# A change to a kernel

A Trainium2 kernel in raw Bass. Each change is traced through the code before it is run; then its result is given, and at the end why.

## The inputs

The reference program's inputs, by name, type and shape:

~~~text
dense_ctx: float32 [512, 16]
ids: int32 [512, 50]
tbl_0: float32 [1250, 300]
tbl_1: float32 [12500, 300]
tbl_2: float32 [1250, 300]
tbl_3: float32 [1250, 300]
tbl_4: float32 [1000, 300]
tbl_5: float32 [1000, 300]
tbl_6: float32 [1250, 300]
tbl_7: float32 [12500, 300]
tbl_8: float32 [12500, 300]
tbl_9: float32 [1250, 300]
tbl_10: float32 [1000, 300]
tbl_11: float32 [1250, 300]
tbl_12: float32 [12500, 300]
tbl_13: float32 [1000, 300]
tbl_14: float32 [1250, 300]
tbl_15: float32 [1250, 300]
tbl_16: float32 [1250, 300]
tbl_17: float32 [1250, 300]
tbl_18: float32 [1250, 300]
tbl_19: float32 [12500, 300]
tbl_20: float32 [1000, 300]
tbl_21: float32 [1000, 300]
tbl_22: float32 [1250, 300]
tbl_23: float32 [1250, 300]
tbl_24: float32 [1000, 300]
tbl_25: float32 [1000, 300]
tbl_26: float32 [1250, 300]
tbl_27: float32 [12500, 300]
tbl_28: float32 [1250, 300]
tbl_29: float32 [1000, 300]
tbl_30: float32 [1000, 300]
tbl_31: float32 [1000, 300]
tbl_32: float32 [1000, 300]
tbl_33: float32 [1000, 300]
tbl_34: float32 [1250, 300]
tbl_35: float32 [1000, 300]
tbl_36: float32 [1000, 300]
tbl_37: float32 [1250, 300]
tbl_38: float32 [1000, 300]
tbl_39: float32 [1250, 300]
tbl_40: float32 [1000, 300]
tbl_41: float32 [1000, 300]
tbl_42: float32 [1000, 300]
tbl_43: float32 [1250, 300]
tbl_44: float32 [1250, 300]
tbl_45: float32 [1250, 300]
tbl_46: float32 [1000, 300]
tbl_47: float32 [1000, 300]
tbl_48: float32 [1000, 300]
tbl_49: float32 [1000, 300]
r_label_embedding: float32 [512, 200, 300]
W_top1: float32 [216, 512]
b_top1: float32 [512]
W_top2: float32 [512, 256]
b_top2: float32 [256]
W_top3: float32 [256, 1]
L0_rec_w1: float32 [300, 8]
L0_rec_b1: float32 [8]
L0_rec_w2: float32 [8, 1]
L0_rec_w3: float32 [300, 8]
L0_rec_b3: float32 [8]
L0_rec_w4: float32 [8, 1]
L0_rec_w5: float32 [600, 300]
L0_rec_b5: float32 [300]
L0_rec_w6: float32 [300, 300]
L0_rec_b6: float32 [300]
L0_rec_w7: float32 [44850, 300]
L0_rec_b7: float32 [300]
L0_rec_w8: float32 [600, 300]
L0_rec_b8: float32 [300]
L0_rec_v: float32 [300, 4]
~~~

## The kernel

This version passes the check below. Lines that stand in the diff are not repeated here, as marked.

~~~python
from contextlib import ExitStack
import numpy as np
# ... lines 3 to 8 stand in the diff
AX = mybir.AxisListType
P = 128
B, F, E, K = 512, 50, 300, 200
T = 8
C = 4
BT = B // P
EC, ECH = 3, E // 3
CTX, H1, H2 = 16, 512, 256
KZ = K // 2
PAD = float(np.float32(-2 ** 32 + 1))
PAIRS = E * (E - 1) // 2
DG, TP = 5, 125
TR = DG * E // TP
ROUNDS = -(-PAIRS // (DG * E))
LAST = PAIRS - (ROUNDS - 1) * DG * E
# ... lines 24 to 39 stand in the diff
    return i, (i + d) % E, q < PAIRS
def build(nc, a, out):
    with ExitStack() as ctx:
        def sb(name, shape, dt=F32):
            return ctx.enter_context(nc.sbuf_tensor(name, shape, dt))
        def pb(name, shape):
# ... lines 46 to 78 stand in the diff
        ones = sb("ones", [1, P])
        z = sb("z", [P, K])
        o8 = sb("o8", [P, E])
        ids = sb("ids", [P, BT, F], I32)
        sa = sb("sa", [P, 2, F])
        es = sb("es", [P, 2, F])
        pr = sb("pr", [P, 2, 2, F])
        absum = sb("absum", [P, F])
        padded = sb("padded", [P, F], I32)
        padrow = sb("padrow", [P, F])
# ... lines 89 to 115 stand in the diff
        s_wsc = sem("score_weights_ready")
        s_g = sem("g_ready")
        s_gp = sem("g_product_ready")
        s_jf = sem("junk_free")
        s_ajf = sem("act_junk_free")
        s_df = sem("diag_free")
        s_sc = sem("scores_ready")
        s_e1 = sem("score_exp_ready")
        s_ab = sem("abs_ready")
        s_ms = sem("mask_steps")
        s_mx = sem("max_ready")
        s_p = sem("softmax_exp_ready")
# ... lines 128 to 141 stand in the diff
        s_o8 = sem("o8_summed")
        s_o8t = sem("o8_taken")
        s_lu = sem("labels_used")
        s_z = sem("z_ready")
        s_zt = sem("z_taken")
        s_ml = sem("tower_products")
        s_mle = sem("tower_evacuated")
        s_out = sem("out_written")
# ... lines 150 to 178 stand in the diff
            sp.dma_start(ctxT, a["ctxT"]).then_inc(s_top, 16)
            sp.dma_start(wt2, a["wt2"].rearrange("(c p) n -> p c n", p=P)).then_inc(s_top, 16)
# ... lines 181 to 196 stand in the diff
        @block.gpsimd
        def _(pool):
            pool.memset(ident[:, :], 0.0).then_inc(s_ident, 1)
            pool.memset(ones[:, :], 1.0).then_inc(s_ident, 1)
            pool.wait_ge(s_ident, 2)
            pool.affine_select(out=ident[:, :], in_=ident[:, :], compare_op=ALU.not_equal, fill=1.0, base=0,
# ... lines 203 to 216 stand in the diff
            dve.wait_ge(s_v, 32)
            dve.tensor_tensor(vi, vi, vj, ALU.mult).then_inc(s_gp, 1)
            dve.wait_ge(s_gp, 1)
            dve.tensor_reduce(g[:, :], vi, AX.X, ALU.add).then_inc(s_g, 1)
            dve.wait_ge(s_wsp, 1)
# ... lines 222 to 239 stand in the diff
                dve.wait_ge(s_e1, 2 * (t + 1))
                for s in range(2):
                    dve.copy_predicated(es[:, s, :], padded[:, :], padrow[:, :]).then_inc(s_ms, 1)
                dve.wait_ge(s_ms, 4 * t + 3)
                dve.tensor_reduce(nmax[:, :], es[:, :, :], AX.X, ALU.max).then_inc(s_ms, 1)
                dve.wait_ge(s_ms, 4 * t + 4)
# ... lines 246 to 309 stand in the diff
                    act.activation(es[:, s, :], sa[:, s, :], ACT.Exp, bias=wsc[:, s, E:E + 1]).then_inc(s_e1, 1)
                act.wait_ge(s_mx, t + 1)
# ... lines 312 to 382 stand in the diff
                    ins = act.activation(h1T[:, m, :], xp[:, 1, m * P:(m + 1) * P], ACT.Relu, bias=bt1[:, m:m + 1])
                ins.then_inc(s_mle, 1)
                act.wait_ge(s_ml, 4 * t + 3)
                for m in range(2):
                    ins = act.activation(h2T[:, m, :], xp[:, 2, m * P:(m + 1) * P], ACT.Relu, bias=bt2[:, m:m + 1])
# ... lines 388 to 393 stand in the diff
                chain(t + 1)
                tower(t)
            tower(BT - 1)
        @block.tensor
        def _(pe):
            pe.wait_ge(s_pre, 32)
            for n in range(2):
                ins = pe.matmul(acc[:, n, 0:E + 1], w12[:, n, :], wsw[:, n, :], start=True, stop=True)
            ins.then_inc(s_wsp, 1)
            pe.wait_ge(s_ident, 3)
            pe.wait_ge(s_wa, 16 * 7)
# ... lines 405 to 500 stand in the diff
                pe.wait_ge(s_ml, 4 * t + 1)
                pe.nop().then_inc(s_zt, 1)
                pe.wait_ge(s_mle, 4 * t + 1)
                pe.wait_ge(s_top, 16 * 7)
                for m in range(4):
                    ms = slice(m * P, (m + 1) * P)
                    for c in range(2):
                        pe.matmul(xp[:, 1, ms], wt1[:, c, ms], zT[:, c, :], start=c == 0, stop=False)
                    ins = pe.matmul(xp[:, 1, ms], wt1c[:, ms], ctxT[:, bass.ds(t * P, P)], start=False, stop=True)
                ins.then_inc(s_ml, 1)
                pe.wait_ge(s_mle, 4 * t + 2)
                for m in range(2):
                    for c in range(4):
                        ins = pe.matmul(xp[:, 2, m * P:(m + 1) * P], wt2[:, c, m * P:(m + 1) * P], h1T[:, c, :],
                                        start=c == 0, stop=c == 3)
                ins.then_inc(s_ml, 1)
                pe.wait_ge(s_mle, 4 * t + 3)
                for c in range(2):
                    ins = pe.matmul(xp[0:1, 0, 0:P], wt3[:, c:c + 1], h2T[:, c, :], start=c == 0, stop=c == 1)
                ins.then_inc(s_ml, 1)
                pe.wait_ge(s_mle, 4 * t + 4)
            chain(0)
            with pe.Fori(0, BT - 1) as t:
                chain(t + 1)
                tower(t)
            tower(BT - 1)
def layout(inputs):
    f = {k: np.ascontiguousarray(v) for k, v in inputs.items()}
    i, j, there = pair_order()
    lo, hi = np.minimum(i, j), np.maximum(i, j)
    row = np.where(there, lo * (2 * E - 1 - lo) // 2 + hi - lo - 1, PAIRS)
    grid = np.full((ROUNDS, TR, P), PAIRS)
# ... lines 533 to 539 stand in the diff
        at[:, :, 0:TP] = np.where(there, n, E).reshape(ROUNDS, TR, TP)
        d[name] = np.ascontiguousarray(v[at.reshape(ROUNDS * TR, P).T])
    d["ids"] = f["ids"]
    d["w13"] = np.stack([np.concatenate([f[f"L0_rec_w{n}"].T, f[f"L0_rec_b{n}"][:, None]], 1) for n in (1, 3)], 1)
    d["w24"] = np.stack([np.repeat(f[f"L0_rec_w{n}"], P, 1) for n in (2, 4)], 1)
    for n in (5, 6, 8):
# ... lines 546 to 552 stand in the diff
    d["bt2"] = np.ascontiguousarray(f["b_top2"].reshape(2, P).T)
    d["ctxT"] = np.ascontiguousarray(f["dense_ctx"].T)
    return {k: np.ascontiguousarray(x) for k, x in d.items()}
def kernel(**inputs):
    import concourse.bacc as bacc
    from concourse.bass_utils import run_bass_kernel_spmd
    nc = bacc.Bacc("TRN2", target_bir_lowering=False, num_devices=1)
    arrays = layout({k: np.asarray(v) for k, v in inputs.items()})
    aps = {k: nc.dram_tensor(f"in_{k}", v.shape, mybir.dt.from_np(v.dtype), kind="ExternalInput").ap()
           for k, v in arrays.items()}
    out = nc.dram_tensor("out_y", (B, 1), F32, kind="ExternalOutput").ap()
    build(nc, aps, out)
    r = run_bass_kernel_spmd(nc, [{f"in_{k}": v for k, v in arrays.items()}], core_ids=[0])
    return r.results[0]["out_y"]
~~~

## The check

Each version is built for the chip and then run in the instruction-level simulator with its race detector on. The run must end, and the outputs must be finite and agree with the reference within bounds. A version can fail by a data race, a semaphore race, a deadlock, NaN or inf, wrong values, a read of memory that it has not written, or a refusal by the build. The simulator fills memory that was never written with NaN and refuses most reads of bytes that still belong to an earlier tile.

## Change 1, to the kernel above

~~~diff
--- before.py
+++ after.py
@@ -3,6 +3,7 @@
 import concourse.bass as bass
 from concourse import mybir
 F32 = mybir.dt.float32
+F32R = mybir.dt.float32r
 I32 = mybir.dt.int32
 ALU = mybir.AluOpType
 ACT = mybir.ActivationFunctionType
@@ -24,16 +25,18 @@
 TLAST = -(-LAST // TP)
 PLAST = LAST - (TLAST - 1) * TP
 HW = E + E // 2
+TH = TR // 2
 GF = 10
 FG = F // GF
-DR = 10
-JR, AJR = 4, 2
+GR = 8
+DR = 5
+JR = 2
 XB = 3
-CR = 4
+CR = 3
 LK = 10
-LR = 10
+LR = 8
 LC = K // LK
-assert TR % XB == 0 and TR % CR == 0 and LC == 2 * LR and LR * LK * E == 2 * F * E
+assert TR % XB == 0 and TR % CR == 0 and (2 * LC) % LR == 0 and LK == GF and GF == 2 * DR and DR * 2 % JR == 0
 def pair_order():
     q = np.arange(ROUNDS * DG * E)
     i, d = q % E, q // E + 1
@@ -46,33 +49,47 @@
             return ctx.enter_context(nc.psum_tensor(name, shape, F32))
         def sem(name):
             return ctx.enter_context(nc.semaphore(name))
-        stream = sb("stream", [P, 2, F * E])
-        x = stream
-        lab = stream[:, :, :].rearrange("p s (r n) -> p (s r) n", r=LR // 2)
-        w7 = sb("w7", [P, 2, TR * E])
-        junk = w7[:, 1, 0:JR * E].rearrange("p (r e) -> p r e", r=JR)
-        ajunk = w7[:, 1, 4 * E:(4 + AJR) * E].rearrange("p (r e) -> p r e", r=AJR)
-        q_sb = w7[:, 1, 6 * E:8 * E].rearrange("p (a e) -> p a e", a=2)
-        qT = w7[0:ECH, 1, 8 * E:8 * E + 2 * EC * P].rearrange("p (c b) -> p c b", c=2 * EC)
+        stream = sb("stream", [P, GR, GF * E])
+        vi, vj = (stream[:, FG, n * ROUNDS * TR * C:(n + 1) * ROUNDS * TR * C]
+                  .rearrange("p (n c) -> p n c", c=C) for n in range(2))
+        raw = sb("raw", [P, 2, TH * E])
+        w7h = sb("w7h", [P, 2, TH * E], F32R)
+        w7l = sb("w7l", [P, 2, TH * E], F32R)
+        q_sb = raw[:, 1, 0:2 * E].rearrange("p (a e) -> p a e", a=2)
+        f6s = q_sb[:, 0, :]
+        qT = raw[0:ECH, 1, 2 * E:2 * E + 2 * EC * P].rearrange("p (c b) -> p c b", c=2 * EC)
+        hT, f6T = qT[:, 0:EC, :], qT[:, EC:2 * EC, :]
+        w12 = raw[0:T, 1, 0:2 * P].rearrange("p (a n) -> p a n", a=2)
+        wsw = raw[0:T, 1, 2 * P:2 * P + 2 * (E + 1)].rearrange("p (a n) -> p a n", a=2)
         cross = sb("cross", [P, BT, DG * E])
         flat = cross[:, :, :].rearrange("p t n -> p (t n)")
-        diag = flat[:, 0:DR * 2 * P].rearrange("p (r a n) -> p r a n", r=DR, a=2)
-        o = DR * 2 * P
-        wsc = flat[:, o:o + 2 * (E + 1)].rearrange("p (a n) -> p a n", a=2)
-        vi, vj = (stream[:, 1, n * ROUNDS * TR * C:(n + 1) * ROUNDS * TR * C]
-                  .rearrange("p (n c) -> p n c", c=C) for n in range(2))
-        wt1 = flat[0:KZ, 0:2 * H1].rearrange("p (c n) -> p c n", c=2)
-        wt1c = flat[0:CTX, 2 * H1:3 * H1]
-        ctxT = flat[0:CTX, 3 * H1:3 * H1 + B]
-        wt2 = flat[:, 4 * H1:4 * H1 + 4 * H2].rearrange("p (c n) -> p c n", c=4)
-        wt3 = flat[:, 4 * H1 + 4 * H2:4 * H1 + 4 * H2 + 2]
-        bt1 = flat[:, 4 * H1 + 4 * H2 + 2:4 * H1 + 4 * H2 + 6]
-        bt2 = flat[:, 4 * H1 + 4 * H2 + 6:4 * H1 + 4 * H2 + 8]
-        crossT = sb("crossT", [P, CR, B])
-        w5 = crossT[0:ECH, :, :].rearrange("p r b -> p (r b)")[:, 0:2 * EC * E].rearrange("p (c e) -> p c e", c=2 * EC)
-        w6 = sb("w6", [ECH, EC, E])
+        taken = [0]
+        def part(n):
+            taken[0] += n
+            assert taken[0] <= BT * DG * E
+            return slice(taken[0] - n, taken[0])
+        diag = flat[:, part(DR * 2 * P)].rearrange("p (r a n) -> p r a n", r=DR, a=2)
+        wsc = flat[:, part(2 * (E + 1))].rearrange("p (a n) -> p a n", a=2)
+        junk = flat[:, part(JR * E)].rearrange("p (r e) -> p r e", r=JR)
+        w5 = flat[0:ECH, part(2 * EC * E)].rearrange("p (c e) -> p c e", c=2 * EC)
+        w6 = flat[0:ECH, part(EC * E)].rearrange("p (c e) -> p c e", c=EC)
+        taken[0] = 0
+        wt1 = flat[0:KZ, part(2 * H1)].rearrange("p (c n) -> p c n", c=2)
+        wt1c = flat[0:CTX, part(H1)]
+        ctxT = flat[0:CTX, part(B)]
+        wt2 = flat[:, part(4 * H2)].rearrange("p (c n) -> p c n", c=4)
+        wt3, bt1, bt2 = flat[:, part(2)], flat[:, part(4)], flat[:, part(2)]
+        f7s = flat[:, part(E)]
+        f7T = flat[0:ECH, part(EC * P)].rearrange("p (c b) -> p c b", c=EC)
+        zT = flat[0:KZ, part(2 * P)].rearrange("p (c b) -> p c b", c=2)
+        h1T = flat[:, part(4 * P)].rearrange("p (c b) -> p c b", c=4)
+        h2T = flat[:, part(2 * P)].rearrange("p (c b) -> p c b", c=2)
+        y_sb = flat[0:1, part(B)]
+        crossTh = sb("crossTh", [P, CR, B], F32R)
+        crossTl = sb("crossTl", [P, CR, B], F32R)
         w8 = sb("w8", [ECH, 2 * EC, E])
         hh = sb("hh", [P, BT, HW])
+        o6 = sb("o6", [P, BT, E])
         g = sb("g", [P, ROUNDS * TR])
         ident = sb("ident", [P, P])
         brow = sb("brow", [1, 4, E])
@@ -89,27 +106,19 @@
         nmax = sb("nmax", [P, 2])
         psum_ = sb("psum_", [P, 2])
         rden = sb("rden", [P, 2, 2])
-        wf = w7[:, 0, :]
-        hcur, f7s, f6s = wf[:, 0:E], wf[:, E:2 * E], wf[:, 2 * E:3 * E]
-        hT, f7T, f6T = (wf[0:ECH, 3 * E + n * EC * P:3 * E + (n + 1) * EC * P]
-                        .rearrange("p (c b) -> p c b", c=EC) for n in range(3))
-        wg = w7[:, 1, :]
-        zT = wg[0:KZ, 0:2 * P].rearrange("p (c b) -> p c b", c=2)
-        h1T = wg[:, 2 * P:6 * P].rearrange("p (c b) -> p c b", c=4)
-        h2T = wg[:, 6 * P:8 * P].rearrange("p (c b) -> p c b", c=2)
-        y_sb = wg[0:1, 8 * P:8 * P + B]
-        w12 = w7[0:T, 1, 6 * E:6 * E + 2 * P].rearrange("p (a n) -> p a n", a=2)
-        wsw = w7[0:T, 1, 6 * E + 2 * P:6 * E + 2 * P + 2 * (E + 1)].rearrange("p (a n) -> p a n", a=2)
         acc = pb("acc", [P, BT, 512])
         xp = pb("xp", [P, XB, 512])
         po8 = pb("po8", [P, 512])
+        ajunk = po8[:, 0:E]
         s_ids = sem("ids_loaded")
         s_pre = sem("pool_weights_loaded")
         s_v = sem("v_loaded")
         s_wa = sem("w5_w6_w8_loaded")
         s_top = sem("top_weights_loaded")
-        s_gat = [[sem(f"gathered_{s}_{n}") for n in range(FG)] for s in range(2)]
-        s_w7 = [sem(f"w7_loaded_{s}") for s in range(2)]
+        s_gat = [sem(f"gathered_{n}") for n in range(GR)]
+        s_raw = [sem(f"w7_loaded_{s}") for s in range(2)]
+        s_wh = sem("w7_high_ready")
+        s_wl = sem("w7_low_ready")
         s_lab = [sem(f"labels_loaded_{s}") for s in range(LR)]
         s_ident = sem("ident_ready")
         s_wsp = sem("score_weights_summed")
@@ -128,14 +137,12 @@
         s_rd = sem("rden_ready")
         s_d = [sem("diag1_ready"), sem("diag2_ready")]
         s_pool = sem("pools_summed")
-        s_qe = sem("q_evacuated")
-        s_qt = sem("q_transposed")
-        s_qte = sem("qT_evacuated")
-        s_h = sem("h_summed")
-        s_he = sem("h_evacuated")
+        s_te = sem("tail_evacuated")
+        s_tp = sem("tail_products")
         s_cr = sem("cross_ready")
         s_xt = sem("cross_transposed")
-        s_ce = sem("crossT_ready")
+        s_ch_ = sem("crossT_high_ready")
+        s_cl = sem("crossT_low_ready")
         s_cf = sem("crossT_free")
         s_ch = sem("chain_products")
         s_che = sem("chain_evacuated")
@@ -150,29 +157,34 @@
         block = ctx.enter_context(nc.Block())
         def scored(t):
             return 2 * F * t
+        def group(t, n):
+            n = FG * t + n
+            return n % GR, 16 * GF * (n // GR + 1)
+        STEPS = 7
+        CHUNKS = BT * LC
         @block.sync
         def _(sp):
             sp.dma_start(ids[:, :, :], a["ids"].rearrange("(t p) f -> p t f", p=P)).then_inc(s_ids, 16)
-            sp.dma_start(w12[:, :, :], a["w24"]).then_inc(s_pre, 16)
-            sp.dma_start(wsw[:, :, :], a["w13"]).then_inc(s_pre, 16)
+            sp.dma_start(w12, a["w24"]).then_inc(s_pre, 16)
+            sp.dma_start(wsw, a["w13"]).then_inc(s_pre, 16)
             sp.dma_start(vi, a["vi"]).then_inc(s_v, 16)
             sp.dma_start(vj, a["vj"]).then_inc(s_v, 16)
             sp.dma_start(w5, a["w5"].rearrange("(c p) e -> p c e", p=ECH)).then_inc(s_wa, 16)
-            sp.dma_start(w6[:, :, :], a["w6"].rearrange("(c p) e -> p c e", p=ECH)).then_inc(s_wa, 16)
+            sp.dma_start(w6, a["w6"].rearrange("(c p) e -> p c e", p=ECH)).then_inc(s_wa, 16)
             sp.dma_start(w8[:, :, :], a["w8"].rearrange("(c p) e -> p c e", p=ECH)).then_inc(s_wa, 16)
             for n, name in enumerate(("b5", "b6", "b7", "b8")):
                 sp.dma_start(brow[0:1, n, :], a[name].rearrange("(o e) -> o e", o=1)).then_inc(s_wa, 16)
-            sp.dma_start(w7[:, 0, :], a["w7"][0]).then_inc(s_w7[0], 16)
-            sp.wait_ge(s_he, BT)
-            sp.dma_start(w7[:, 1, :], a["w7"][1]).then_inc(s_w7[1], 16)
-            lab_d = a["lab"].rearrange("(t p) (h s n) -> t h s p n", p=P, h=2, s=LR)
+            sp.dma_start(raw[:, 0, :], a["w7"][0, 0]).then_inc(s_raw[0], 16)
+            sp.wait_ge(s_pool, BT)
             for s in range(LR):
-                sp.dma_start(lab[:, s, :], lab_d[0, 0, s]).then_inc(s_lab[s], 16)
-            with sp.Fori(1, ROUNDS // 2) as r:
+                sp.dma_start(stream[:, s, :], a["lab"][s]).then_inc(s_lab[s], 16)
+            sp.wait_ge(s_te, STEPS * BT)
+            sp.dma_start(raw[:, 1, :], a["w7"][0, 1]).then_inc(s_raw[1], 16)
+            with sp.Fori(1, ROUNDS) as r:
                 for s in range(2):
-                    sp.wait_ge(s_cf, TR * (2 * r + s - 1) + CR)
-                    sp.dma_start(w7[:, s, :], a["w7"][bass.ds(2 * r + s, 1), :, :].rearrange("r p n -> (r p) n"))\
-                      .then_inc(s_w7[s], 16)
+                    sp.wait_ge(s_wl, 2 * r + s - 1)
+                    sp.dma_start(raw[:, s, :], a["w7"][bass.ds(r, 1), s, :, :].rearrange("r p n -> (r p) n"))\
+                      .then_inc(s_raw[s], 16)
             sp.wait_ge(s_xt, TR * (ROUNDS - 1) + TLAST)
             sp.dma_start(wt1, a["wt1"][0:K, :].rearrange("(c p) n -> p c n", p=KZ)).then_inc(s_top, 16)
             sp.dma_start(wt1c, a["wt1"][K:K + CTX, :]).then_inc(s_top, 16)
@@ -181,16 +193,11 @@
             sp.dma_start(wt3, a["wt3"]).then_inc(s_top, 16)
             sp.dma_start(bt1, a["bt1"]).then_inc(s_top, 16)
             sp.dma_start(bt2, a["bt2"]).then_inc(s_top, 16)
-            def load_labels(t, half):
+            with sp.Fori(1, CHUNKS // LR) as r:
                 for s in range(LR):
-                    sp.wait_ge(s_lu, LR * (2 * t + half - 1) + s + 1)
-                    src = lab_d[t, half, s] if isinstance(t, int) else \
-                        lab_d[bass.ds(t, 1), half, s].rearrange("t p n -> (t p) n")
-                    sp.dma_start(lab[:, s, :], src).then_inc(s_lab[s], 16)
-            with sp.Fori(0, BT - 1) as t:
-                load_labels(t, 1)
-                load_labels(t + 1, 0)
-            load_labels(BT - 1, 1)
+                    sp.wait_ge(s_lu, LR * (r - 1) + s + 1)
+                    sp.dma_start(stream[:, s, :], a["lab"][bass.ds(LR * r + s, 1), :, :].rearrange("c p n -> (c p) n"))\
+                      .then_inc(s_lab[s], 16)
             sp.wait_ge(s_mle, 4 * BT)
             sp.dma_start(out.rearrange("b o -> o b"), y_sb).then_inc(s_out, 16)
             sp.wait_ge(s_out, 16)
@@ -203,14 +210,22 @@
                                pattern=[[-1, P]], channel_multiplier=1).then_inc(s_ident, 1)
             pool.wait_ge(s_ids, 16)
             for t in range(BT):
-                if t == 1:
-                    pool.wait_ge(s_g, 1)
                 for f in range(F):
-                    if t >= 2 and f % GF == 0:
-                        pool.wait_ge(s_df, F * (t - 2) + f + GF + DR)
-                    pool.indirect_dma_start(x[:, t % 2, f * E:(f + 1) * E], None, a[f"tbl_{f}"],
-                                            bass.IndirectOffsetOnAxis(ids[:, t, f:f + 1], 0))\
-                        .then_inc(s_gat[t % 2][f // GF], 16)
+                    slot, _ = group(t, f // GF)
+                    if f % GF == 0:
+                        n = FG * t + f // GF
+                        if n == FG:
+                            pool.wait_ge(s_g, 1)
+                        if n >= GR:
+                            pool.wait_ge(s_df, GF * (n - GR + 1) + DR)
+                    at = f % GF * E
+                    pool.indirect_dma_start(stream[:, slot, at:at + E], None, a[f"tbl_{f}"],
+                                            bass.IndirectOffsetOnAxis(ids[:, t, f:f + 1], 0)).then_inc(s_gat[slot], 16)
+            with pool.Fori(0, ROUNDS) as r:
+                for s in range(2):
+                    pool.wait_ge(s_wh, 2 * r + s + 1)
+                    pool.tensor_tensor(w7l[:, s, :], raw[:, s, :], w7h[:, s, :].bitcast(F32), ALU.subtract)\
+                        .then_inc(s_wl, 1)
         @block.vector
         def _(dve):
             dve.memset(padrow[:, :], PAD).then_inc(s_jf, JR)
@@ -222,18 +237,15 @@
             for n in range(2):
                 dve.tensor_copy(wsc[:, n, :], acc[:, n, 0:E + 1]).then_inc(s_wsc, 1)
             dve.wait_ge(s_wsc, 2)
-            def score(t, n, j):
+            def score(t, grp, i, j):
+                slot, _ = group(t, grp)
+                f = DR * i + j
                 for s in range(2):
-                    m = 2 * j + s
-                    dve.wait_ge(s_jf, scored(t) + 2 * (n - j) + m + 1)
-                    dve.scalar_tensor_tensor(junk[:, m % JR, :], x[:, t % 2, bass.ds(n * E, E)], 1.0,
+                    dve.wait_ge(s_jf, scored(t) + 2 * (GF * grp + f) + s + 1)
+                    dve.scalar_tensor_tensor(junk[:, s, :], stream[:, slot, bass.ds(f * E, E)], 1.0,
                                              wsc[:, s, 0:E], ALU.mult, ALU.mult,
-                                             accum_out=sa[:, s, bass.ds(n, 1)]).then_inc(s_jf, 1)
-            def gathered(t):
-                for grp in range(FG):
-                    dve.wait_ge(s_gat[t % 2][grp], 16 * GF * (t // 2 + 1))
+                                             accum_out=sa[:, s, bass.ds(GF * grp + f, 1)]).then_inc(s_jf, 1)
             def softmax(t):
-                dve.wait_ge(s_jf, scored(t + 1) + JR)
                 dve.wait_ge(s_ab, t + 1)
                 dve.tensor_scalar(padded[:, :], absum[:, :], 0.0, None, ALU.is_equal).then_inc(s_ms, 1)
                 dve.wait_ge(s_ms, 4 * t + 1)
@@ -246,64 +258,77 @@
                 dve.tensor_scalar(nmax[:, :], nmax[:, :], -1.0, None, ALU.mult).then_inc(s_mx, 1)
                 dve.wait_ge(s_p, 2 * (t + 1))
                 dve.reciprocal(rden[:, t % 2, :], psum_[:, :]).then_inc(s_rd, 1)
-            gathered(0)
-            with dve.Fori(0, FG) as grp:
-                for j in range(GF):
-                    score(0, GF * grp + j, j)
-            softmax(0)
-            dve.wait_ge(s_ident, 3)
-            for t in range(BT):
-                if t + 1 < BT:
-                    gathered(t + 1)
-                    dve.wait_ge(s_e1, 2 * (t + 1))
-                with dve.Fori(0, FG) as grp:
-                    for j in range(GF):
-                        n = GF * grp + j
-                        dve.wait_ge(s_df, F * t + n + 1)
-                        dve.tensor_scalar(diag[:, j, 0, :], ident[:, :], pr[:, t % 2, 0, bass.ds(n, 1)], None,
-                                          ALU.mult).then_inc(s_d[0], 1)
-                        if t + 1 < BT:
-                            score(t + 1, n, j)
+            for t in range(-1, BT):
+                for grp in range(FG):
+                    if t + 1 < BT:
+                        slot, count = group(t + 1, grp)
+                        dve.wait_ge(s_gat[slot], count)
+                    if t < 0:
+                        with dve.Fori(0, 2) as i:
+                            for j in range(DR):
+                                score(0, grp, i, j)
+                        continue
+                    if t == 0:
+                        dve.wait_ge(s_ident, 3)
+                    with dve.Fori(0, 2) as i:
+                        for j in range(DR):
+                            f = GF * grp + DR * i + j
+                            dve.wait_ge(s_df, F * t + f + 1)
+                            dve.tensor_scalar(diag[:, j, 0, :], ident[:, :], pr[:, t % 2, 0, bass.ds(f, 1)], None,
+                                              ALU.mult).then_inc(s_d[0], 1)
+                            if t + 1 < BT:
+                                score(t + 1, grp, i, j)
                 if t + 1 < BT:
                     softmax(t + 1)
-            dve.wait_ge(s_he, BT)
-            def products(r, after):
-                for d in range(DG):
-                    if after:
-                        last = min((E * (d + 1) - 1) // TP, TR - 1)
-                        dve.wait_ge(s_xt, TR * (r - 1) + last + 1)
-                    dve.tensor_tensor(cross[:, :, d * E:(d + 1) * E], hh[:, :, 0:E],
-                                      hh[:, :, bass.ds(DG * r + d + 1, E)], ALU.mult).then_inc(s_cr, 1)
-            products(0, False)
-            with dve.Fori(1, ROUNDS) as r:
-                products(r, True)
-            with dve.Fori(0, BT) as t:
-                dve.wait_ge(s_o8, t + 1)
-                dve.wait_ge(s_zt, t + 1)
-                dve.tensor_copy(o8[:, :], po8[:, 0:E]).then_inc(s_o8t, 1)
-                dve.wait_ge(s_o8t, t + 1)
-                for c in range(LC):
-                    dve.wait_ge(s_lab[c % LR], 16 * (2 * t + c // LR + 1))
+            def product(r, d):
+                dve.tensor_tensor(cross[:, :, d * E:(d + 1) * E], hh[:, :, 0:E],
+                                  hh[:, :, bass.ds(DG * r + d + 1, E)], ALU.mult).then_inc(s_cr, 1)
+            def low(r, k, rows):
+                n = TR * r + k
+                dve.wait_ge(s_ch_, n + 1)
+                dve.scalar_tensor_tensor(crossTl[0:rows, k % CR, :], xp[0:rows, k % XB, :], g[0:rows, bass.ds(n, 1)],
+                                         crossTh[0:rows, k % CR, :].bitcast(F32), ALU.mult, ALU.subtract)\
+                   .then_inc(s_cl, 1)
+            def round_(r, tiles, rows_last, more):
+                for k in range(tiles):
+                    low(r, k, TP if k + 1 < tiles else rows_last)
+                    for d in range(DG):
+                        if more and k == min((E * (d + 1) - 1) // TP, TR - 1):
+                            dve.wait_ge(s_xt, TR * r + k + 1)
+                            product(r + 1, d)
+            dve.wait_ge(s_tp, (STEPS - 1) * (BT - 1) + 4)
+            for d in range(DG):
+                product(0, d)
+            with dve.Fori(0, ROUNDS - 1) as r:
+                round_(r, TR, TP, True)
+            round_(ROUNDS - 1, TLAST, PLAST, False)
+            with dve.Fori(0, BT // 2) as h:
+                for c in range(2 * LC):
+                    if c % LC == 0:
+                        t = 2 * h + c // LC
+                        dve.wait_ge(s_o8, t + 1)
+                        dve.wait_ge(s_zt, t + 1)
+                        dve.tensor_tensor(o8[:, :], po8[:, 0:E], o6[:, bass.ds(t, 1), :].rearrange("p t e -> p (t e)"),
+                                          ALU.add).then_inc(s_o8t, 1)
+                        dve.wait_ge(s_o8t, t + 1)
+                    dve.wait_ge(s_lab[c % LR], 16 * (2 * LC // LR * h + c // LR + 1))
                     for k in range(LK):
-                        sl = lab[:, c % LR, k * E:(k + 1) * E]
-                        col = c * LK + k
+                        sl = stream[:, c % LR, k * E:(k + 1) * E]
+                        col = c % LC * LK + k
                         ins = dve.tensor_tensor_reduce(sl, sl, o8[:, :], 1.0, 0.0, ALU.mult, ALU.add,
                                                        z[:, col:col + 1])
                     ins.then_inc(s_lu, 1)
-                dve.wait_ge(s_lu, LC * (t + 1))
-                dve.nop().then_inc(s_z, 1)
         @block.scalar
         def _(act):
             act.wait_ge(s_wsc, 2)
-            def absum_of(t, n, j):
-                act.wait_ge(s_ajf, F * t + n + 1)
-                act.activation(ajunk[:, j % AJR, :], x[:, t % 2, bass.ds(n * E, E)], ACT.Abs,
-                               accum_out=absum[:, bass.ds(n, 1)]).then_inc(s_ajf, 1)
-            def gathered(t):
-                for grp in range(FG):
-                    act.wait_ge(s_gat[t % 2][grp], 16 * GF * (t // 2 + 1))
+            def absum_of(t, grp, i, j):
+                slot, _ = group(t, grp)
+                f = DR * i + j
+                act.wait_ge(s_ajf, F * t + GF * grp + f + 1)
+                act.activation(ajunk, stream[:, slot, bass.ds(f * E, E)], ACT.Abs,
+                               accum_out=absum[:, bass.ds(GF * grp + f, 1)]).then_inc(s_ajf, 1)
             def softmax(t):
-                act.wait_ge(s_ajf, F * (t + 1) + AJR)
+                act.wait_ge(s_ajf, F * (t + 1) + 1)
                 act.nop().then_inc(s_ab, 1)
                 act.wait_ge(s_jf, scored(t + 1) + JR)
                 for s in range(2):
@@ -312,71 +337,99 @@
                 for s in range(2):
                     act.activation(pr[:, t % 2, s, :], es[:, s, :], ACT.Exp, bias=nmax[:, s:s + 1],
                                    accum_out=psum_[:, s:s + 1]).then_inc(s_p, 1)
-            def tail(t):
-                act.wait_ge(s_pool, t + 1)
-                act.wait_ge(s_rd, t + 1)
-                for s in range(2):
-                    act.activation(q_sb[:, s, :], acc[:, 2 * (t % 2) + s, 0:E], ACT.Copy,
-                                   scale=rden[:, t % 2, s:s + 1]).then_inc(s_qe, 1)
-                act.wait_ge(s_qt, t + 1)
-                for s in range(2):
-                    act.activation(qT[:, EC * s:EC * (s + 1), :],
-                                   xp[0:ECH, s, 0:EC * P].rearrange("p (c b) -> p c b", c=EC), ACT.Copy)\
-                       .then_inc(s_qte, 1)
-                act.wait_ge(s_h, t + 1)
-                act.activation(hh[:, t, 0:E], xp[:, 2, 0:E], ACT.Copy)
-                act.activation(hh[:, t, E:HW], xp[:, 2, 0:HW - E], ACT.Copy).then_inc(s_he, 1)
-            gathered(0)
-            with act.Fori(0, FG) as grp:
-                for j in range(GF):
-                    absum_of(0, GF * grp + j, j)
-            softmax(0)
-            act.wait_ge(s_ident, 3)
-            for t in range(BT):
                 act.wait_ge(s_p, 2 * (t + 1))
-                if t + 1 < BT:
-                    gathered(t + 1)
-                    act.wait_ge(s_ms, 4 * (t + 1))
-                with act.Fori(0, FG) as grp:
-                    for j in range(GF):
-                        n = GF * grp + j
-                        act.wait_ge(s_df, F * t + n + 1)
-                        act.activation(diag[:, j, 1, :], ident[:, :], ACT.Copy,
-                                       scale=pr[:, t % 2, 1, bass.ds(n, 1)]).then_inc(s_d[1], 1)
-                        if t + 1 < BT:
-                            absum_of(t + 1, n, j)
+            def chunks(ap):
+                return ap.rearrange("p (c b) -> p c b", b=P)
+            def tail(t, n):
+                if n:
+                    act.wait_ge(s_tp, (STEPS - 1) * t + n)
+                if n == 0:
+                    act.wait_ge(s_pool, t + 1)
+                    act.wait_ge(s_rd, t + 1)
+                    for s in range(2):
+                        ins = act.activation(q_sb[:, s, :], acc[:, 2 * (t % 2) + s, 0:E], ACT.Copy,
+                                             scale=rden[:, t % 2, s:s + 1])
+                elif n == 1:
+                    for s in range(2):
+                        ins = act.activation(qT[:, EC * s:EC * (s + 1), :], chunks(xp[0:ECH, s, 0:EC * P]), ACT.Copy)
+                elif n == 2:
+                    act.activation(hh[:, t, 0:E], xp[:, 2, 0:E], ACT.Copy)
+                    ins = act.activation(hh[:, t, E:HW], xp[:, 2, 0:HW - E], ACT.Copy)
+                elif n == 3:
+                    ins = act.activation(hT, chunks(xp[0:ECH, 0, 0:EC * P]), ACT.Copy)
+                elif n == 4:
+                    ins = act.activation(f6s, xp[:, 1, 0:E], ACT.Copy)
+                elif n == 5:
+                    ins = act.activation(f6T, chunks(xp[0:ECH, 0, 0:EC * P]), ACT.Copy)
+                elif n == 6:
+                    ins = act.activation(o6[:, t, :], xp[:, 2, 0:E], ACT.Copy)
+                ins.then_inc(s_te, 1)
+            for t in range(-1, BT):
+                if t >= 1:
+                    tail(t - 1, 0)
+                for grp in range(FG):
+                    if t + 1 < BT:
+                        slot, count = group(t + 1, grp)
+                        act.wait_ge(s_gat[slot], count)
+                        if t >= 0:
+                            act.wait_ge(s_ms, 4 * (t + 1))
+                    with act.Fori(0, 2) as i:
+                        for j in range(DR):
+                            f = GF * grp + DR * i + j
+                            if t >= 0:
+                                act.wait_ge(s_df, F * t + f + 1)
+                                act.wait_ge(s_ident, 3)
+                                act.activation(diag[:, j, 1, :], ident[:, :], ACT.Copy,
+                                               scale=pr[:, t % 2, 1, bass.ds(f, 1)]).then_inc(s_d[1], 1)
+                            if t + 1 < BT:
+                                absum_of(t + 1, grp, i, j)
+                    if t >= 1:
+                        tail(t - 1, grp + 1)
+                if t >= 1:
+                    tail(t - 1, FG + 1)
                 if t + 1 < BT:
                     softmax(t + 1)
-                tail(t)
-            act.wait_ge(s_g, 1)
+            for n in range(STEPS):
+                tail(BT - 1, n)
+            def high(r, s):
+                act.wait_ge(s_raw[s], 16 * (r + 1))
+                if not isinstance(r, int):
+                    act.wait_ge(s_cf, TR * r + TH * (s - 1) + CR)
+                act.activation(w7h[:, s, :], raw[:, s, :], ACT.Copy).then_inc(s_wh, 1)
             def evacuate(r, k, rows):
                 n = TR * r + k
                 act.wait_ge(s_xt, n + 1)
                 act.wait_ge(s_cf, n + 1)
-                act.activation(crossT[0:rows, k % CR, :], xp[0:rows, k % XB, :], ACT.Copy,
-                               scale=g[0:rows, bass.ds(n, 1)]).then_inc(s_ce, 1)
-            with act.Fori(0, ROUNDS - 1) as r:
-                for k in range(TR):
-                    evacuate(r, k, TP)
+                act.activation(crossTh[0:rows, k % CR, :], xp[0:rows, k % XB, :], ACT.Copy,
+                               scale=g[0:rows, bass.ds(n, 1)]).then_inc(s_ch_, 1)
+            def round_(r, tiles, rows_last, more):
+                for k in range(tiles):
+                    evacuate(r, k, TP if k + 1 < tiles else rows_last)
+                    if k == 2 and not (isinstance(r, int) and r == 0):
+                        high(r, 1)
+                    if k == 8 and more:
+                        high(r + 1, 0)
+            act.wait_ge(s_g, 1)
+            high(0, 0)
+            high(0, 1)
+            round_(0, TR, TP, False)
+            act.wait_ge(s_raw[0], 32)
+            act.wait_ge(s_cf, TR - TH + CR)
+            act.activation(w7h[:, 0, :], raw[:, 0, :], ACT.Copy).then_inc(s_wh, 1)
+            with act.Fori(1, ROUNDS - 1) as r:
+                round_(r, TR, TP, True)
+            act.wait_ge(s_raw[1], 16 * ROUNDS)
+            act.wait_ge(s_cf, TR * (ROUNDS - 1) + CR)
+            act.activation(w7h[:, 1, :], raw[:, 1, :], ACT.Copy).then_inc(s_wh, 1)
             for k in range(TLAST):
                 evacuate(ROUNDS - 1, k, TP if k + 1 < TLAST else PLAST)
             def chain(t):
-                act.wait_ge(s_cf, TR * (ROUNDS - 1) + TLAST + CR)
-                act.activation(hcur, hh[:, bass.ds(t, 1), 0:E].rearrange("p t e -> p (t e)"), ACT.Copy)
                 act.activation(f7s, acc[:, bass.ds(t, 1), 0:E].rearrange("p t e -> p (t e)"), ACT.Copy).then_inc(s_che, 1)
-                act.wait_ge(s_ch, 3 * t + 1)
-                act.activation(hT, xp[0:ECH, 0, 0:EC * P].rearrange("p (c b) -> p c b", c=EC), ACT.Copy)
-                act.activation(f7T, xp[0:ECH, 1, 0:EC * P].rearrange("p (c b) -> p c b", c=EC), ACT.Copy)\
-                   .then_inc(s_che, 1)
-                act.wait_ge(s_ch, 3 * t + 2)
-                act.activation(f6s, xp[:, 2, 0:E], ACT.Copy).then_inc(s_che, 1)
-                act.wait_ge(s_ch, 3 * t + 3)
-                act.activation(f6T, xp[0:ECH, 0, 0:EC * P].rearrange("p (c b) -> p c b", c=EC), ACT.Copy)\
-                   .then_inc(s_che, 1)
+                act.wait_ge(s_ch, t + 1)
+                act.activation(f7T, chunks(xp[0:ECH, 0, 0:EC * P]), ACT.Copy).then_inc(s_che, 1)
             def tower(t):
                 act.wait_ge(s_ml, 4 * t + 1)
-                act.activation(zT, xp[0:KZ, 0, 0:2 * P].rearrange("p (c b) -> p c b", c=2), ACT.Copy)\
-                   .then_inc(s_mle, 1)
+                act.activation(zT, chunks(xp[0:KZ, 0, 0:2 * P]), ACT.Copy).then_inc(s_mle, 1)
                 act.wait_ge(s_top, 16 * 7)
                 act.wait_ge(s_ml, 4 * t + 2)
                 for m in range(4):
@@ -388,6 +441,7 @@
                 ins.then_inc(s_mle, 1)
                 act.wait_ge(s_ml, 4 * t + 4)
                 act.activation(y_sb[:, bass.ds(t * P, P)], xp[0:1, 0, 0:P], ACT.Copy).then_inc(s_mle, 1)
+            act.wait_ge(s_cf, TR * (ROUNDS - 1) + TLAST + CR)
             chain(0)
             with act.Fori(0, BT - 1) as t:
                 act.wait_ge(s_o8, t + 1)
@@ -405,96 +459,98 @@
             pe.wait_ge(s_wsc, 2)
             pe.nop().then_inc(s_df, DR)
             pe.nop().then_inc(s_cf, CR)
-            pe.nop().then_inc(s_ajf, AJR)
+            pe.nop().then_inc(s_ajf, 1)
             pe.nop().then_inc(s_zt, 1)
+            def weighted(t, grp, i, j, start, stop):
+                slot, _ = group(t, grp)
+                f = DR * i + j
+                for s in range(2):
+                    pe.wait_ge(s_d[s], F * t + GF * grp + f + 1)
+                    ins = pe.matmul(acc[:, 2 * (t % 2) + s, 0:E], diag[:, j, s, :], stream[:, slot, bass.ds(f * E, E)],
+                                    start=start, stop=stop, skip_group_check=True)
+                ins.then_inc(s_df, 1)
+            def tail(t, n):
+                pe.wait_ge(s_te, STEPS * t + n)
+                if n == 1:
+                    for s in range(2):
+                        for c in range(EC):
+                            ins = pe.transpose(xp[0:ECH, s, c * P:(c + 1) * P], q_sb[:, s, c * ECH:(c + 1) * ECH],
+                                               ident[:, :])
+                elif n in (3, 5):
+                    src = hh[:, t, :] if n == 3 else f6s
+                    for c in range(EC):
+                        ins = pe.transpose(xp[0:ECH, 0, c * P:(c + 1) * P], src[:, c * ECH:(c + 1) * ECH], ident[:, :])
+                else:
+                    bank, row, left, right = {2: (2, 0, qT, w5), 4: (1, 1, hT, w6), 6: (2, 3, f6T, w8)}[n]
+                    count = 2 * EC if n == 2 else EC
+                    pe.matmul(xp[:, bank, 0:E], ones[:, :], brow[:, row, :], start=True, stop=False)
+                    for c in range(count):
+                        ins = pe.matmul(xp[:, bank, 0:E], left[:, c, :], right[:, c, :], start=False,
+                                        stop=c == count - 1)
+                ins.then_inc(s_tp, 1)
             for t in range(BT):
-                gat = s_gat[t % 2]
                 for grp in range(FG):
-                    pe.wait_ge(gat[grp], 16 * GF * (t // 2 + 1))
-                def weighted(f, j, start, stop):
-                    for s in range(2):
-                        pe.wait_ge(s_d[s], F * t + f + 1)
-                        ins = pe.matmul(acc[:, 2 * (t % 2) + s, 0:E], diag[:, j, s, :],
-                                        x[:, t % 2, bass.ds(f * E, E)], start=start, stop=stop,
-                                        skip_group_check=True)
-                    ins.then_inc(s_df, 1)
-                for j in range(GF):
-                    weighted(j, j, j == 0, False)
-                with pe.Fori(1, FG) as grp:
-                    for j in range(GF):
-                        weighted(GF * grp + j, j, False, j == GF - 1)
+                    slot, count = group(t, grp)
+                    pe.wait_ge(s_gat[slot], count)
+                    if grp in (0, FG - 1):
+                        for f in range(GF):
+                            weighted(t, grp, f // DR, f % DR, grp == 0 and f == 0, grp > 0 and f == GF - 1)
+                    else:
+                        with pe.Fori(0, 2) as i:
+                            for j in range(DR):
+                                weighted(t, grp, i, j, False, False)
+                    if t >= 1:
+                        tail(t - 1, grp + 1)
                 pe.wait_ge(s_df, F * (t + 1) + DR)
                 pe.nop().then_inc(s_pool, 1)
-                pe.wait_ge(s_qe, 2 * (t + 1))
-                for s in range(2):
-                    for c in range(EC):
-                        ins = pe.transpose(xp[0:ECH, s, c * P:(c + 1) * P], q_sb[:, s, c * ECH:(c + 1) * ECH], ident[:, :])
-                ins.then_inc(s_qt, 1)
-                pe.wait_ge(s_qte, 2 * (t + 1))
-                pe.matmul(xp[:, 2, 0:E], ones[:, :], brow[:, 0, :], start=True, stop=False)
-                for c in range(2 * EC):
-                    ins = pe.matmul(xp[:, 2, 0:E], qT[:, c, :], w5[:, c, :], start=False, stop=c == 2 * EC - 1)
-                ins.then_inc(s_h, 1)
-            pe.wait_ge(s_he, BT)
+                if t >= 1:
+                    tail(t - 1, STEPS - 1)
+            for n in range(1, STEPS):
+                tail(BT - 1, n)
+            pe.wait_ge(s_te, STEPS * BT)
             for t in range(BT):
                 pe.matmul(acc[:, t, 0:E], ones[:, :], brow[:, 2, :], start=True, stop=False, skip_group_check=True)
             def transpose(r, k, rows):
-                lo, hi = TP * k // E, (TP * k + rows - 1) // E
+                hi = (TP * k + rows - 1) // E
                 if k == 0 or hi > (TP * k - 1) // E:
                     pe.wait_ge(s_cr, DG * r + hi + 1)
                 for t in range(BT):
                     ins = pe.transpose(xp[0:rows, k % XB, t * P:(t + 1) * P], cross[:, t, TP * k:TP * k + rows], ident[:, :])
                 ins.then_inc(s_xt, 1)
-            def multiply(r, k, rows, slot, last=False):
-                pe.wait_ge(s_ce, TR * r + k + 1)
+            def multiply(r, k, rows, last=False):
+                if k % TH == 0:
+                    pe.wait_ge(s_wl, 2 * r + k // TH + 1)
+                pe.wait_ge(s_cl, TR * r + k + 1)
+                s, cols = k // TH, slice(k % TH * E, (k % TH + 1) * E)
                 for t in range(BT):
-                    ins = pe.matmul(acc[:, t, 0:E], crossT[0:rows, k % CR, t * P:(t + 1) * P],
-                                    w7[0:rows, slot, k * E:(k + 1) * E], start=False, stop=last, skip_group_check=True)
+                    bs = slice(t * P, (t + 1) * P)
+                    for left, right in ((crossTh, w7h), (crossTh, w7l), (crossTl, w7h)):
+                        ins = pe.matmul(acc[:, t, 0:E], left[0:rows, k % CR, bs], right[0:rows, s, cols],
+                                        start=False, stop=last and left is crossTl, skip_group_check=True)
                 ins.then_inc(s_cf, 1)
-            def round_(r, slot):
-                pe.wait_ge(s_w7[slot], 16 * ((r - slot) // 2 + 1) if isinstance(r, int) else 16 * (r2 + 1))
-                for k in range(TR):
-                    if k + 2 < TR:
-                        transpose(r, k + 2, TP)
-                    elif not isinstance(r, int) or r + 1 < ROUNDS:
-                        transpose(r + 1, k + 2 - TR, TP)
-                    multiply(r, k, TP, slot)
             transpose(0, 0, TP)
             transpose(0, 1, TP)
-            with pe.Fori(0, ROUNDS // 2 - 1) as r2:
-                round_(2 * r2, 0)
-                round_(2 * r2 + 1, 1)
-            round_(ROUNDS - 2, 0)
-            pe.wait_ge(s_w7[1], 16 * (ROUNDS // 2))
+            with pe.Fori(0, ROUNDS - 1) as r:
+                for k in range(TR):
+                    transpose(r + (k + 2) // TR, (k + 2) % TR, TP)
+                    multiply(r, k, TP)
             for k in range(TLAST):
                 if k + 2 < TLAST:
                     transpose(ROUNDS - 1, k + 2, TP if k + 3 < TLAST else PLAST)
-                multiply(ROUNDS - 1, k, TP if k + 1 < TLAST else PLAST, 1, last=k + 1 == TLAST)
+                multiply(ROUNDS - 1, k, TP if k + 1 < TLAST else PLAST, last=k + 1 == TLAST)
             def chain(t):
-                pe.wait_ge(s_che, 4 * t + 1)
-                for s, src in enumerate((hcur, f7s)):
-                    for c in range(EC):
-                        ins = pe.transpose(xp[0:ECH, s, c * P:(c + 1) * P], src[:, c * ECH:(c + 1) * ECH], ident[:, :])
+                pe.wait_ge(s_che, 2 * t + 1)
+                for c in range(EC):
+                    ins = pe.transpose(xp[0:ECH, 0, c * P:(c + 1) * P], f7s[:, c * ECH:(c + 1) * ECH], ident[:, :])
                 ins.then_inc(s_ch, 1)
-                pe.wait_ge(s_che, 4 * t + 2)
-                pe.matmul(xp[:, 2, 0:E], ones[:, :], brow[:, 1, :], start=True, stop=False)
-                for c in range(EC):
-                    ins = pe.matmul(xp[:, 2, 0:E], hT[:, c, :], w6[:, c, :], start=False, stop=c == EC - 1)
-                ins.then_inc(s_ch, 1)
-                pe.wait_ge(s_che, 4 * t + 3)
-                for c in range(EC):
-                    ins = pe.transpose(xp[0:ECH, 0, c * P:(c + 1) * P], f6s[:, c * ECH:(c + 1) * ECH], ident[:, :])
-                ins.then_inc(s_ch, 1)
-                pe.wait_ge(s_che, 4 * t + 4)
+                pe.wait_ge(s_che, 2 * t + 2)
                 if not isinstance(t, int):
                     pe.wait_ge(s_o8t, t)
-                pe.matmul(po8[:, 0:E], ones[:, :], brow[:, 3, :], start=True, stop=False)
-                for c in range(2 * EC):
-                    left = f6T[:, c, :] if c < EC else f7T[:, c - EC, :]
-                    ins = pe.matmul(po8[:, 0:E], left, w8[:, c, :], start=False, stop=c == 2 * EC - 1)
+                for c in range(EC):
+                    ins = pe.matmul(po8[:, 0:E], f7T[:, c, :], w8[:, EC + c, :], start=c == 0, stop=c == EC - 1)
                 ins.then_inc(s_o8, 1)
             def tower(t):
-                pe.wait_ge(s_z, t + 1)
+                pe.wait_ge(s_lu, LC * (t + 1))
                 for c in range(2):
                     ins = pe.transpose(xp[0:KZ, 0, c * P:(c + 1) * P], z[:, c * KZ:(c + 1) * KZ], ident[:, :])
                 ins.then_inc(s_ml, 1)
@@ -533,7 +589,8 @@
     grid[:, :, 0:TP] = row.reshape(ROUNDS, TR, TP)
     w7 = np.concatenate([f["L0_rec_w7"], np.zeros((1, E), np.float32)])
     d = {f"tbl_{n}": f[f"tbl_{n}"] for n in range(F)}
-    d["w7"] = w7[grid.transpose(0, 2, 1)].reshape(ROUNDS, P, TR * E)
+    halves = grid.reshape(ROUNDS, 2, TH, P).transpose(0, 1, 3, 2)
+    d["w7"] = w7[halves].reshape(ROUNDS, 2, P, TH * E)
     v = np.concatenate([f["L0_rec_v"], np.zeros((1, C), np.float32)])
     for name, n in (("vi", i), ("vj", j)):
         at = np.full((ROUNDS, TR, P), E)
@@ -546,7 +603,7 @@
         d[f"w{n}"] = f[f"L0_rec_w{n}"]
     for n in (5, 6, 7, 8):
         d[f"b{n}"] = f[f"L0_rec_b{n}"]
-    d["lab"] = f["r_label_embedding"].reshape(B, K * E)
+    d["lab"] = f["r_label_embedding"].reshape(BT, P, LC, LK * E).transpose(0, 2, 1, 3).reshape(BT * LC, P, LK * E)
     d["wt1"], d["wt2"] = f["W_top1"], f["W_top2"]
     d["wt3"] = np.ascontiguousarray(f["W_top3"].reshape(2, P).T)
     d["bt1"] = np.ascontiguousarray(f["b_top1"].reshape(4, P).T)
~~~

### Trace

1. The diff, hunk by hunk.
- Header: adds `F32R`, `TH=6`, `GR=8`; sets `DR=5`, `JR=2`, `CR=3`, `LR=8`.
- Buffers: `stream` becomes 8 slots of 3000 columns; `raw`, `w7h`, `w7l`, `crossTh`, `crossTl`, `o6` are new; `flat` is carved by `part`; `ajunk` moves to PSUM `po8`.
- Semaphores: `s_gat[8]`, `s_raw`, `s_wh`, `s_wl`, `s_te`, `s_tp`, `s_ch_`, `s_cl` replace older ones.
- SP: loads go to `raw`, label chunks to `stream`.
- Pool: gathers by `group`, then computes `w7l`.
- DVE: scoring merged into one loop, `low`, label loop over `h`.
- ACT: `tail` in seven steps, `high`, shorter `chain`.
- PE: `tail` interleaved, three F32R products per tile.
- Host: `w7` in halves, `lab` by chunk.

2. Constants and space. PAIRS=44850, TR=12, ROUNDS=30, LAST=1350, TLAST=11, PLAST=100, LC=20, CHUNKS=80. Bytes per partition: stream 96000, raw+w7h+w7l 43200, cross 24000, crossTh/l 12288, w8 7200, hh 7200, o6 4800, g 1440, brow 4800, and about 6056 for the rest: near 206984 of about 212,800. That is about 5.7 KiB to spare. PSUM is 4+3+1=8 banks. First carving of `flat`: 1280+602+600+1800+900=5182; second: 1024+512+512+1024+8+300+384+256+512+256+512=5300; both stay under 6000. In `raw[:,1]`, q_sb and qT take 600+768=1368 of 1800.

3. Can a gather overwrite a live slot? Group n uses slot n%8; 20 groups exist. For n=8 the pool does `pool.wait_ge(s_df, GF * (n - GR + 1) + DR)`=15, the initial 5 plus ten products, so group 0 has been read by PE. DVE and ACT read it earlier: `pr` needs `s_jf` at 102 and `s_ajf` at 51 first. For n=19 the count is 125: group 11. Slot 5 holds vi/vj (2880 of 3000 columns); n=5 is gated by `pool.wait_ge(s_g, 1)`. The wait value for n=8 is 320, and its DMAs start only after 160 was consumed, so no other increments can meet a wait.

4. Does the merged loop lock? At t, grp, DVE waits for gather 5(t+1)+grp, which needs PE to finish a group three earlier than the one now being made. That group's diags are already issued. Diag slot j=f%5 waits `s_df` ≥ 50t+f+1, so index f-5 is done. ACT `tail(t-1, grp+1)` waits for PE's tail step, placed after the same group's products, whose diags ACT issued just before. PE step n needs `s_te` 7t+n, which ACT has raised one group earlier; step 6 needs ACT's step 5, issued after group 4. No cycle appears.

5. The softmax lost `dve.wait_ge(s_jf, scored(t + 1) + JR)`. Who now orders `sa`? ACT waits for that count before writing `es`, and DVE waits `s_e1` before touching `es`. ACT rewrites `absum` only after `s_ms` ≥ 4(t+1). Junk slot s at use m waits `s_jf` ≥ m+1, so use m-2 is over.

6. Tail buffers. Step 1 writes xp banks 0,1; 2 writes bank 2; 3 bank 0; 4 bank 1; 5 bank 0; 6 bank 2, each after `s_te` shows the previous evacuation. `hT` overlays qT's first half: ACT writes it at `s_tp` 6t+3, past PE's step-2 reads. `f6s` overlays q_sb at 6t+4, past step 1. For acc, tile t+1 reuses the banks of t-1; PE's own `tail(t-1,1)` had waited for their evacuation. `ajunk` is an fp32 ACT write in bank 7, which PE first writes in `chain(0)`, far behind. That is legal by the Trainium skill's PSUM page, which allows ScalarE 4-byte writes.

7. When DVE starts `product(0, d)`, is all of flat free? The wait is 6*3+4=22, the end of step 4 for t=3. PE matmuls complete in program order (the skill's TensorE page), so w5 (step 2), w6 (step 4) and every diag are read. `hh[:,3]` was written before step 3. ACT's `wsc` bias reads precede its last softmax. Steps 5 and 6 use raw, w8 and brow, not flat. Closed.

8. `raw` and the halves. First trip: ACT `high(0,0)` waits `s_raw[0]`=16; raw[1] is loaded only after `s_te` 28, hence after PE read f6T. Pool waits `s_wh` 1, then subtracts; SP reloads raw[0] at r=1 with `s_wl` ≥ 1, raw[1] with ≥ 2. After round 0, ACT waits `s_cf` 9: six products of the first half plus 3. Middle, r=10: at k=2 `high(10,1)` waits 123, round 9 complete; at k=8 `high(11,0)` waits 129, first half of round 10 complete. Those equal the waits the evacuations at k=2 and k=8 already meet, so no new blocking. Last: `s_raw[1]` 480 and `s_cf` 351 before `evacuate(29,0)`; PE needs no evacuated round-29 tile to get there. PE's `s_wl` waits reach 59 and 60. Pool's reads of w7h precede those multiplies, hence precede the overwrites.

9. xp and crossT rings. Could PE overwrite bank k%3 while DVE `low` reads? `transpose(k+2)` hits the bank of k-1 and follows `multiply(k-1)`, which waited `s_cl` for k-1. DVE reads xp after `s_ch_`, so ACT and DVE do not collide on one bank. crossTh slot n%3 waits `s_cf` ≥ n+1, so multiply n-3, and with it `low(n-3)`, is done.

10. Products against transposes: d=0..4 fire after k=2,4,7,9,11 with `s_xt` 12r+k+1. PE `transpose(r+1,0)` at step 10 needs product d=0, made at DVE step 2. Product d=4 needs `transpose(r,11)`, issued at PE step 9. Highest hh index: 5*29+5+300=450=HW. The last round has tile 10 with 100 rows in all three engines; `s_xt` ends at 359, `s_cf` at 362.

11. F32R operands: ACT, DVE and Pool produce them, and `.bitcast(F32)` reads the rounded high part back. DVE takes one PSUM input, Pool none. High×high, high×low and low×high keep near-fp32 accuracy. The skill lists no F32R operand rule that 300 moving columns would break; whether the builder has another is not visible.

12. Tail end. The top weights wait on `s_xt` 359; ACT's f7s waits `s_cf` 362, in disjoint columns. `chain(t+1)` rewrites f7T after `s_o8` t+1. The o8 sum takes b8 and f6 from `o6`, f7 from `po8`: complete. Label wait 16*(5h+c//8+1) matches global chunk 40h+c in slot c%8; reload waits `s_lu` 8(r-1)+s+1. PE reads z after `s_lu` 20(t+1), replacing `s_z`; DVE rewrites z after `s_zt` t+1.

13. Host layout: `halves` is [30,2,128,6], matching `raw` columns k%6; `lab` is [80,128,3000], with chunk t*20+c. Both agree with the device indices.

14. Weighing: no ordering, index or space fault was found. The riskiest new access is the DVE/ACT shared use of xp and crossT, closed by `dve.wait_ge(s_ch_, n + 1)` and `pe.wait_ge(s_cl, TR * r + k + 1)`. The remaining doubt is a builder rule on F32R. The forecast is a pass.

Verdict before the run: it passes the check (chance of passing: 82 in 100).

### Result

The version passed the check.

## Why change 1 passed

A near version deadlocked:

~~~text
DeadlockException: Deadlock detected!
simulate(): machine quiescent with 27 timeline(s) still parked — deadlock:
  core 0 I-10639: parked on SemWait { wait: SyncWait { sync_type: semaphore, id: 146, ant_name: Some("cross_ready"), wait_mode: sem_ge_imm, wait_value: Some(1), wait_reg: None }, receive_overhead_ns: 29 }
  core 0 I-11231: parked on SemWait { wait: SyncWait { sync_type: semaphore, id: 116, ant_name: Some("w7_low_ready"), wait_mode: sem_ge_reg, wait_value: None, wait_reg: Some("SP_tmp_83") }, receive_overhead_ns: 0 }
[cut]
~~~

From that version to this one:

~~~diff
--- before.py
+++ after.py
@@ -140,5 +140,4 @@
         s_te = sem("tail_evacuated")
         s_tp = sem("tail_products")
-        s_he = sem("h_evacuated")
         s_cr = sem("cross_ready")
         s_xt = sem("cross_transposed")
@@ -298,6 +297,5 @@
                             dve.wait_ge(s_xt, TR * r + k + 1)
                             product(r + 1, d)
-            dve.wait_ge(s_tp, (STEPS - 1) * BT)
-            dve.wait_ge(s_he, BT)
+            dve.wait_ge(s_tp, (STEPS - 1) * (BT - 1) + 4)
             for d in range(DG):
                 product(0, d)
~~~

The fragile place is the DVE hand-over from scoring to pair products. `product(0, d)` overwrites `cross`, whose bytes also hold `diag`, `w5` and `w6`, and reads columns of `hh` in all four tiles. It is kept right by `dve.wait_ge(s_tp, (STEPS - 1) * (BT - 1) + 4)`, which is 22. `tail` increments `s_tp` six times per tile, so 22 is met when step 4 of tile 3, the last reader of `w6`, completes; steps 5 and 6 touch none of those bytes.

The near version waited for 24, which PE's 4 × 6 increments can meet, and then for `s_he` to reach `BT`. The change moved that increment to `s_te`. The passing version does not declare `s_he`, and the two versions differ only here, so nothing in the near version increments it. DVE stops before its first product.

The message's wait on `cross_ready` for 1 is then likely PE in `transpose(0, 0, TP)`. The wait on `w7_low_ready` through `SP_tmp_83` is likely SP's reload loop at its third wait, value 3, since ACT's second fill of `w7h[:, 0, :]`, after `round_(0, TR, TP, False)`, needs products that never come. The DVE wait itself is not in the printed part.

The deciding rule, that a wait nothing increments never ends, comes from the code, and the message agrees. A wait for 24 without `s_he` was not run.

The trace in hindsight. Step 7 decided it: it recomputed 22 and named the reads of `w5`, `w6` and `diag` and the write of `hh[:,3]` that this covers. Step 4 found the interleaved tail free of a cycle, and step 10 the product-to-transpose order.

One clause of step 7 is wrong: the last `wsc` bias reads are part of ACT's last softmax and do not precede it. DVE waits `s_e1` for them in its own softmax, so the conclusion stands. Recounted: 206984 bytes; carvings 5182 and 5300; gather gates 15 and 125; `s_cf` waits 9, 123, 129 and 351; final counts 359 and 362.

Step 11 rested partly on a guess about accuracy and the builder's F32R rules; the result settles both for this check, not for the chip. The trace never listed the old `s_he` waits one by one, which is where the near version failed.

To carry over. When a change moves a producer's increments to a new semaphore, search every remaining wait on the old one, and recount each replaced wait against the last reader of the bytes about to be overwritten.
